# A change to a kernel

A Trainium2 kernel in raw Bass. Each change is traced through the code before it is run; then its result is given, and at the end why.

## The inputs

From the reference program:

~~~python
kernel_name = 'mk_decoder_postln_d2_seqx_r4_977c6f'
~~~

The reference program's inputs, by name, type and shape:

~~~text
x: float32 [8, 256, 512]
ctx_1024: float32 [8, 256, 256]
fside_BxSx2_0: float32 [8, 256, 2]
mask_BxS2_bf1: bool [8, 256]
L0_attn_Wq: float32 [512, 2048]
L0_attn_Wk: float32 [512, 512]
L0_attn_Wv: float32 [512, 512]
L0_attn_Wo: float32 [2048, 512]
L0_xattn_Wq: float32 [512, 2048]
L0_xattn_Wk: float32 [256, 1024]
L0_xattn_Wv: float32 [256, 1024]
L0_xattn_Wo: float32 [2048, 512]
L0_ffn_gate_w: float32 [8, 512]
L0_ffn_W: float32 [512, 512]
L0_ffn_atoms: float32 [64, 4096]
L0_ffn_expert_atom_weights: float32 [8, 64]
L0_ffn_importance: float32 [8, 4096]
L0_ffn_mask_idx: int32 [4096]
L1_attn_Wq: float32 [512, 512]
L1_attn_Wk: float32 [512, 128]
L1_attn_Wv: float32 [512, 128]
L1_attn_Wo: float32 [512, 512]
L1_xattn_Wq: float32 [512, 512]
L1_xattn_Wkv: float32 [256, 1024]
L1_xattn_Wout: float32 [512, 512]
L1_xattn_bout: float32 [512]
L1_ffn_SU_ug: float32 [512]
L1_ffn_SU_dp: float32 [2048]
L1_ffn_Wscale_ug: float32 [4096]
L1_ffn_Wscale_dp: float32 [512]
L1_ffn_W_up: float32 [2048, 512]
L1_ffn_W_gate: float32 [2048, 512]
L1_ffn_W_down: float32 [512, 2048]
~~~

## The kernel

This version passes the check below. Parts that the changes do not touch are left out, as marked.

~~~python
import numpy as np
import concourse.bass as bass
from concourse import mybir
from contextlib import ExitStack
FP32 = mybir.dt.float32
INT32 = mybir.dt.int32
FP32R = mybir.dt.float32r
BF16 = mybir.dt.bfloat16
ALU = mybir.AluOpType
ACT = mybir.ActivationFunctionType
AX = mybir.AxisListType
P = 128
BATCH, SEQ, DIM = 8, 256, 512
# ... lines 14 to 65 left out
        self.bank = [self.banks[i // 2][:, i % 2, :] for i in range(8)]
# ... lines 67 to 83 left out
        self.buf, self.size, self.at = buf, size, 0
# ... lines 85 to 154 left out
def attention_wide(nc, chip, w, groups, scale, wo_dram, load=None, ctx_dram=None, mask_dram=None, table=None):
    H, HD = 16, 128
# ... lines 157 to 159 left out
    PAIRS = H // 2
    NK, NV = groups // 2, TILES * KVW // 512
    NJ = NK + NV + PAIRS + 2 + (2 if cross else 0)
# ... lines 163 to 195 left out
    with c:
        s = {n: c.enter_context(nc.semaphore(f"{n}_{tag}")) for n in (
            "xs_ready", "proj_ready", "proj_copied",
            "scores_ready", "masked", "exp_ready", "probs_ready", "probsT_ready",
            "probsT_copied", "heads_ready", "heads_copied", "out_ready", "x_ready", "out_read", "ctx_loaded", "ctx_used", "mask_loaded", "bias_ready",
# ... lines 201 to 203 left out
        c.callback(clear_semaphores, nc, list(s.values()) + lo_made + w.semaphores())
        def queries_done(it, pair):
            return it * NJ + (NJ - 2 - PAIRS) + pair + 3
        block = c.enter_context(nc.Block())
        @block.sync
        def _(sp):
# ... lines 210 to 216 left out
            for slot in range(2):
                sp.wait_ge(lo_made[slot], PAIRS // 2)
# ... lines 219 to 228 left out
        def _(pool):
            for pair in range(PAIRS):
                cols, slot = slice(2 * pair * HD, 2 * (pair + 1) * HD), pair % 2
                whole, hi = w.wq_whole[:, :, cols], w.wq_hi[:, :, cols]
                if pair % (PAIRS // QCHUNKS) == 0:
                    pool.wait_ge(w.wq_loaded[pair * QCHUNKS // PAIRS], 16)
# ... lines 235 to 242 left out
            for slot in range(2):
                pool.wait_ge(lo_stored[slot], 16 * (PAIRS // 2))
            def read_back(it, sets):
                for pair in range(PAIRS):
                    pool.wait_ge(s["proj_ready"], queries_done(it, pair - 2) if pair >= 2 else queries_done(it - 1, pair + PAIRS - 2))
                    pool.dma_start(wq_lo[pair % 2][:, :, :], wq_lo_dram[pair, :, :, :]).then_inc(lo_there[pair % 2], 16)
                    if sets:
                        n = (it - 1) * PAIRS + pair
                        table.add_sets(pool, range(sets * n, sets * (n + 1)))
            WITH_SETS = 2 if table else 0
            for it in range(1, BATCH):
                read_back(it, SETS // (WITH_SETS * PAIRS) if it <= WITH_SETS else 0)
            for slot in range(2):
                pool.wait_ge(lo_there[slot], 16 * (PAIRS // 2) * (BATCH - 1))
        @block.tensor
        def _(pe):
# ... lines 259 to 267 left out
            def sequence(it):
# ... lines 269 to 304 left out
                def query(h):
                    nonlocal pair_bank
                    pair, i = divmod(h, 2)
                    if i == 0:
                        if isinstance(it, int):
                            pe.wait_ge(lo_made[pair % 2], pair // 2 + 1)
                        else:
                            pe.wait_ge(lo_there[pair % 2], (it - 1) * (16 * (PAIRS // 2)) + 16 * (pair // 2 + 1))
# ... lines 313 to 322 left out
                def scores(h):
                    pe.wait_ge(s["proj_copied"], it * NJ + (NJ - 2 - PAIRS) + h // 2 + 3)
# ... lines 325 to 341 left out
                def values(h):
                    pe.wait_ge(s["probsT_copied"], it * H + h + 1)
                    if h >= 1:
                        pe.wait_ge(s["heads_copied"], it * H + h)
                    g = h * groups // H
                    for k in range(TILES):
                        q0 = 0 if cross else k * P
                        last = pe.matmul(obank[:, (h % 2) * SEQ + q0:(h % 2 + 1) * SEQ], v[:, k, g * HD:(g + 1) * HD],
                                         probsT[:, h % 2, k * SEQ + q0:(k + 1) * SEQ],
                                         start=(k == 0), stop=(k == TILES - 1), skip_group_check=True)
                    last.then_inc(s["heads_ready"], 1)
                def output(h0, h1):
                    if h0 == 0:
                        pe.wait_ge(w.wo_loaded, 16)
                    pe.wait_ge(s["heads_copied"], it * H + h1)
# ... lines 357 to 362 left out
                for step in range(H + 6):
# ... lines 364 to 375 left out
                    if step >= 6:
                        values(step - 6)
# ... lines 378 to 385 left out
        def _(act):
# ... lines 387 to 395 left out
            with act.Fori(0, BATCH) as it:
# ... lines 397 to 418 left out
                for step in range(H + 5):
                    if step < H and step % 2 == 0:
                        evacuate(qT[:, step // 2 % 2, :])
                    if 1 <= step <= H:
# ... lines 423 to 428 left out
                        last.then_inc(s["exp_ready"], 1)
# ... lines 430 to 436 left out
                    if step >= 5:
                        h = step - 5
                        act.wait_ge(s["heads_ready"], it * H + h + 1)
                        copy(oT[:, h, :], obank[:, (h % 2) * SEQ:(h % 2 + 1) * SEQ]).then_inc(s["heads_copied"], 1)
        @block.vector
        def _(dve):
# ... lines 443 to 453 left out
            with dve.Fori(0, BATCH) as it:
# ... lines 455 to 460 left out
                for step in range(H + 4):
# ... lines 462 to 487 left out
                    if 1 <= step <= H:
                        h = step - 1
                        dve.wait_ge(s["exp_ready"], it * H + h + 1)
# ... lines 491 to 535 left out
def start(nc, chip, x_dram, const_dram, t, atoms_dram, mix_dram, importance_dram, index_dram, load_weights):
# ... lines 537 to 548 left out
    before = carve(SETS)
    earlier = big[:, 4096:4096 + SETS * P].rearrange("p (i s) -> p i s", i=SETS)
# ... lines 551 to 553 left out
    with c:
# ... lines 555 to 558 left out
        c.callback(clear_semaphores, nc, list(s.values()))
# ... lines 560 to 717 left out
def experts(nc, chip, t, gate_dram, w_dram, rotary):
# ... lines 719 to 725 left out
    at = DC * DIM
# ... lines 727 to 743 left out
    before = carve(NTILE + 1, EXPERTS)
# ... lines 745 to 760 left out
    with c:
        s = {n: c.enter_context(nc.semaphore(f"{n}_m")) for n in (
            "w_loaded", "gate_loaded", "chunk_used", "chunk_used2", "wT_ready", "wT_copied", "xs_ready",
            "xT_ready", "xT_copied", "logits_ready", "logits_read", "margin_ready", "exp_ready", "sent_ready",
# ... lines 765 to 792 left out
        def _(pe):
# ... lines 794 to 852 left out
            def slot_body(it, last_slots):
                for k in range(UNROLL):
                    if k + 1 < UNROLL:
                        turn_slot(it, k + 1)
                    elif not last_slots:
# ... lines 858 to 877 left out
        def _(act):
# ... lines 879 to 907 left out
            act.activation(d, d, ACT.Exp).then_inc(s["exp_ready"], 1)
# ... lines 909 to 934 left out
        def _(dve):
# ... lines 936 to 953 left out
            def pick(values, top, rank_top, chosen):
                dve.tensor_reduce(top, values, AX.X, ALU.max)
                dve.drain()
                dve.tensor_tensor(key, values, wide(top), ALU.is_equal)
# ... lines 958 to 1011 left out
            dve.wait_ge(s["exp_ready"], 1)
# ... lines 1013 to 1091 left out
NH, VW = 32, 32
# ... lines 1093 to 1095 left out
        self.bank, self.ready, self.engine, self.nth, self.free = {}, {}, {}, {}, {}
# ... lines 1097 to 1104 left out
def attention_narrow(nc, chip, rotary, self_weights, cross_weights, ctx_dram, bias_dram):
    ITEMS = 2 * BATCH
    PAIRS = NH // 2
    SCALE = 0.25
    ROWS = 3 * HW
    SLOT_PAIRS = 3
# ... lines 1111 to 1117 left out
    def step(n, at):
        f = n - 1 if n >= 1 else None
        g = n + 1 if n + 1 < ITEMS else None
        e = n + 2 if n + 2 < ITEMS else None
# ... lines 1122 to 1143 left out
    before = (order(0, ["xT0", "xT1", "k0", "k1", "v0", "v1", "kT00", "kT01", "q0", "kT10", "kT11", "q1"]
                    + [f"qT{t}{i}" for i in range(4) for t in range(TILES)] + list(range(PAIRS)) + ["negA"])
              + order(1, ["xT0", "xT1"]))
    after = order(ITEMS - 1, ["h0", "h2", "h1", "h3", "hT0", "hT1", "out0", "out1"])
    whole = before + [u for n in range(ITEMS) for at in range(PAIRS) for slot in step(n, at) for u in slot] + after
# ... lines 1149 to 1155 left out
    qT, kT = sb("qT", [P, 2, PAIRS, SEQ], FP32R), sb("kT", [P, 2, PAIRS, SEQ], FP32R)
# ... lines 1157 to 1161 left out
    probsT = sb("probsT", [P, SLOT_PAIRS, 2, 2 * SEQ])
# ... lines 1163 to 1175 left out
    with c:
        s = {n: c.enter_context(nc.semaphore(f"{n}_n")) for n in (
# ... lines 1178 to 1180 left out
            "negA_there", "negB_there", "scoresT_ready", "exp_ready", "values_ready", "heads_copied", "x_ready")}
        block = c.enter_context(nc.Block())
        @block.sync
        def _(sp):
# ... lines 1185 to 1189 left out
            for n in range(ITEMS):
# ... lines 1191 to 1197 left out
            sp.wait_ge(s["x_ready"], ITEMS)
# ... lines 1199 to 1219 left out
        def _(pe):
# ... lines 1221 to 1226 left out
                pe.wait_ge(s[f"prep_{uses.engine[name, n]}"], uses.nth[name, n])
            def four(b, block):
                for i in range(4):
                    last = pe.transpose(b[:, P * i:P * (i + 1)], block(i), chip.ident)
                return last
            def project(b, src, t, w, width, chunks):
                for cc in range(chunks):
                    last = pe.matmul(b[:, 0:width], src[:, cc, t * P:(t + 1) * P], w[:, cc, :],
                                     start=(cc == 0), stop=(cc == chunks - 1))
                return last
            def prepare(name, n):
                b = claim(name, n)
                if name in ("xT0", "xT1"):
                    if cross(n):
                        pe.wait_ge(s["x_ready"], batch_of(n) + 1)
                    j = int(name[2])
                    last = four(b, lambda i: x_tile(n, i % 2)[:, (2 * j + i // 2) * P:(2 * j + i // 2 + 1) * P])
                elif name == "ctxT":
                    pe.wait_ge(s["ctx_loaded"], 16 * (batch_of(n) + 1))
                    last = four(b, lambda i: ctx_sb[:, i % 2, i // 2 * P:(i // 2 + 1) * P])
                elif name in ("k0", "k1"):
                    if name == "k0":
                        read("ctxT" if cross(n) else "xT1", n)
                        pe.wait_ge(s["wk_cross_loaded" if cross(n) else "wk_loaded"], 16)
                    last = project(b, kv_src(n), int(name[1]), wk(n), kv_heads(n) * HW, kv_chunks(n))
                elif name in ("v0", "v1"):
                    if name == "v0":
                        pe.wait_ge(s["wv_cross_loaded" if cross(n) else "wv_loaded"], 16)
                    last = project(b, kv_src(n), int(name[1]), wv(n), kv_heads(n) * HW, kv_chunks(n))
                elif name in ("q0", "q1"):
                    if name == "q0":
                        read("xT1", n)
                        pe.wait_ge(s["wq_cross_loaded" if cross(n) else "wq_loaded"], 16)
                    last = project(b, xT, int(name[1]), wq, DIM, DC)
                elif name[0:2] in ("kT", "qT"):
                    t, n4 = int(name[2]), int(name[3])
                    pe.wait_ge(s["split"], 4 * n + (0 if name[0] == "k" else 2) + t + 1)
                    blocks = parts[:, t, :, :].rearrange("p (b two) w -> p b (two w)", two=2)
                    last = four(b, lambda i: blocks[:, 4 * n4 + i, :])
                else:
                    i = "AB".index(name[3])
                    pe.wait_ge(s["neg_ready"], 2 * n + i + 1)
                    for t in range(TILES):
                        last = pe.transpose(b[0:NH, t * P:(t + 1) * P],
                                            neg_hl[:, i, t, :, :].rearrange("p l h -> p (l h)"), chip.ident)
                last.then_inc(s["prep_ready"], 1)
            def first_scores(n, pair):
                if pair % 4 == 0:
                    read(f"qT0{pair // 4}", n)
                    read(f"qT1{pair // 4}", n)
                pe.wait_ge(s["scores_read"], n * PAIRS + pair)
                for t in range(TILES):
                    for h in (2 * pair, 2 * pair + 1):
                        q = qT[half(h, ROWS), n % 2, pair, t * P:(t + 1) * P]
                        if cross(n):
                            out, keys = score[:, h % 2, t * SEQ:(t + 1) * SEQ], SEQ
                        else:
                            out, keys = score[:, h % 2, t * P:t * P + (t + 1) * P], (t + 1) * P
                        last = pe.matmul(out, q, kT[half(h, ROWS), n % 2, key_block(n, h), 0:keys],
                                         start=(t == 0), stop=cross(n), skip_group_check=True)
                        if cross(n) and t == TILES - 1:
                            last.then_inc(s["scores_ready"], 1)
                if not cross(n):
                    for h in range(2):
                        pe.matmul(masked(score[:, h, :]), ident16[:, :], own16[:, :].unsqueeze(1).to_broadcast([P, 2, P]),
                                  start=False, stop=True, skip_group_check=True).then_inc(s["scores_ready"], 1)
            def second_scores(n, pair):
                if pair % 8 == 0:
                    pe.wait_ge(s["negA_there" if pair == 0 else "negB_there"], 64 * (n + 1))
                pe.wait_ge(s["exp_ready"], n * PAIRS + pair)
                for k in range(TILES):
                    for h in (2 * pair, 2 * pair + 1):
                        keys = kT[half(h, ROWS + 2), n % 2, key_block(n, h), k * P:(k + 1) * P]
                        q0 = 0 if cross(n) else k * P
                        last = pe.matmul(scoreT[:, h % 2, k * SEQ:(k + 1) * SEQ - q0], keys,
                                         qT[half(h, ROWS + 2), n % 2, pair, q0:SEQ],
                                         start=(k == 0), stop=cross(n), skip_group_check=True)
                        if cross(n) and k == TILES - 1:
                            last.then_inc(s["scoresT_ready"], 1)
                if not cross(n):
# ... lines 1307 to 1324 stand in the diff
                                         probsT[:, (n * PAIRS + h // 2) % SLOT_PAIRS, h % 2, k * SEQ:(k + 1) * SEQ - q0],
                                         start=(k == 0), stop=(k == TILES - 1), skip_group_check=True)
                        if k == TILES - 1:
                            last.then_inc(s["values_ready"], 1)
            def finish(name, n):
                b = claim(name, n)
                i = int(name[-1])
                if name[:-1] == "h":
                    pe.wait_ge(s["heads_copied"], 8 * n + 4 * (i % 2) + 4)
                    t = i // 2
                    last = four(b, lambda j: heads[:, 4 * (i % 2) + j, t * P:(t + 1) * P])
                elif name[:-1] == "hT":
                    read(f"h{2 + i}", n)
                    last = four(b, lambda j: heads_n[:, j % 2, (2 * i + j // 2) * P:(2 * i + j // 2 + 1) * P])
                else:
                    if i == 0:
                        read("hT1" if cross(n) else "h3", n)
                        pe.wait_ge(s["wo_cross_loaded" if cross(n) else "wo_loaded"], 16)
                    for j in range(DC):
                        if cross(n):
                            a = headsT[:, j, i * P:(i + 1) * P]
                        else:
                            a = heads_n[:, j % 2, 2 * i * P + j // 2:2 * (i + 1) * P:2]
                        last = pe.matmul(b[:, :], a, wo[:, j, :], start=(j == 0), stop=(j == DC - 1))
                last.then_inc(s["prep_ready"], 1)
            def emit(name, n):
                if isinstance(name, int):
                    first_scores(n, name)
                elif name[0] == "h" or name[0:3] == "out":
                    finish(name, n)
                else:
                    prepare(name, n)
            pe.wait_ge(s["consts_ready"], 1)
            for name, n in before:
                emit(name, n)
            for n in range(ITEMS):
                for at in range(PAIRS):
                    second_scores(n, at)
                    early, late = step(n, at)
# ... lines 1364 to 1375 stand in the diff
        def _(act):
            copy = lambda dst, src: act.activation(dst, src, ACT.Copy)
            flat = lambda a: a.rearrange("p a b -> p (a b)")
            def evacuate(name, n):
                act.wait_ge(s["prep_ready"], uses.ready[name, n])
                b = prep[uses.bank[name, n]]
                if name in ("xT0", "xT1"):
                    j = int(name[2])
                    last = copy(flat(xT[:, 2 * j:2 * j + 2, :]), b[:, :])
                elif name == "ctxT":
                    last = copy(flat(ctxT[:, :, :]), b[:, :])
                elif name in ("v0", "v1"):
                    last = copy(v[:, n % 2, int(name[1]), 0:kv_heads(n) * VP].rearrange("p (h w) -> p h w", w=VP)[:, :, 0:HW],
                                b[:, 0:kv_heads(n) * HW].rearrange("p (h w) -> p h w", w=HW))
                elif name[0:2] in ("kT", "qT"):
                    t, i = int(name[2]), int(name[3])
                    dst = (kT if name[0] == "k" else qT)[:, n % 2, 4 * i:4 * i + 4, t * P:(t + 1) * P]
                    last = copy(dst, b[:, :].rearrange("p (g q) -> p g q", g=4))
                elif name[0:3] == "neg":
                    i = "AB".index(name[3])
                    if n >= 1:
                        act.wait_ge(s[f"{name}_there"], 64 * n)
                    last = copy(negT[0:NH, i, :], b[0:NH, 0:SEQ])
                else:
                    j = int(name[2])
                    last = copy(flat(headsT[:, 2 * j:2 * j + 2, :]), b[:, :])
                last.then_inc(s["prep_act"], 1)
            def mine(ops):
                return [(x, n) for x, n in ops if isinstance(x, str) and uses.engine[x, n] == "act"]
            def exponentials(n, pair):
# ... lines 1406 to 1412 stand in the diff
            def keep_heads(n, quad):
                turn_ = n * 8 + quad
                act.wait_ge(s["values_ready"], 4 * (turn_ + 1))
                if n >= 1:
                    act.wait_ge(s["prep_ready"], uses.ready["h2" if quad < 4 else "h3", n - 1])
                col = turn_ % 2 * SEQ
                copy(heads[:, quad, :], hbank[:, col:col + SEQ]).then_inc(s["heads_copied"], 1)
            act.wait_ge(s["consts_ready"], 1)
            for name, n in mine(before):
                evacuate(name, n)
            for n in range(ITEMS):
                for at in range(PAIRS):
                    exponentials(n, at)
                    early, late = step(n, at)
                    for name, item in mine(early):
                        evacuate(name, item)
                    if at == 0 and n >= 1:
                        keep_heads(n - 1, 7)
                    elif at >= 2 and at % 2 == 0:
                        keep_heads(n, at // 2 - 1)
                    for name, item in mine(late):
                        evacuate(name, item)
            keep_heads(ITEMS - 1, 7)
            for name, n in mine(after):
                evacuate(name, n)
        @block.vector
        def _(dve):
            def take(name, n):
                dve.wait_ge(s["prep_ready"], uses.ready[name, n])
                return prep[uses.bank[name, n]]
            def rotate(name, n):
                t = int(name[1])
                q = name[0] == "q"
                heads_ = NH if q else kv_heads(n)
                width = heads_ * HW
                b = take(name, n)[:, 0:width].rearrange("p (h w) -> p h w", w=HW)
                if cross(n):
                    tile = batch_of(n) * TILES + t
                    cos, sin = rotary.cos[:, tile, :], rotary.sin[:, tile, :]
                else:
                    cos = chip.const[:, C_COS + HW * t:C_COS + HW * (t + 1)]
                    sin = chip.const[:, C_SIN + HW * t:C_SIN + HW * (t + 1)]
                wide = lambda a, w: a.unsqueeze(1).to_broadcast([P, heads_, w])
                r = rot[:, 0:width].rearrange("p (h w) -> p h w", w=HW)
                u = turn[:, 0:width].rearrange("p (h w) -> p h w", w=HW)
                dve.tensor_tensor(r, b, wide(cos, HW), ALU.mult)
                for i in range(2):
                    to, other = ((slice(i, HW, 2), slice(1 - i, HW, 2)) if cross(n) else
                                 (slice(8 * i, 8 * i + 8), slice(8 - 8 * i, 16 - 8 * i)))
                    last = dve.tensor_tensor(u[:, :, to], b[:, :, other], wide(sin[:, to], 8), ALU.mult)
                last.then_inc(s["prep_dve"], 1)
                dve.drain()
                dve.tensor_tensor(r, r, u, ALU.add)
                dve.drain()
                if q:
                    dve.wait_ge(s["prep_ready"], max(uses.ready[f"kT{t}{i}", n] for i in turns(n)))
                twice = r.unsqueeze(2).to_broadcast([P, heads_, 2, HW])
                if q or cross(n):
                    d = parts[:, t, :, :].rearrange("p h (a w) -> p h a w", w=HW)
                    hi, lo = d[:, :, 0:3:2, :] if q else d[:, :, 0:2, :], d[:, :, 1 if q else 2, :]
                    dve.tensor_copy(hi.bitcast(FP32R), twice)
                    dve.drain()
                    last = dve.tensor_tensor(lo, r, d[:, :, 0, :], ALU.subtract)
                else:
                    d = parts[:, t, 0:2 * heads_, :].rearrange("p (h c) (a w) -> p c h a w", c=2, w=HW)
                    for i in range(2):
                        dve.tensor_copy(d[:, i, :, 0:2, :].bitcast(FP32R), twice)
                    dve.drain()
                    for i in range(2):
                        last = dve.tensor_tensor(d[:, i, :, 2, :], r, d[:, 0, :, 0, :], ALU.subtract)
                last.then_inc(s["split"], 1)
                dve.drain()
            def maxima(n, pair):
                dve.wait_ge(s["scores_ready"], 2 * (n * PAIRS + pair + 1))
                at = pair // 8 * 16 + pair % 8
                if cross(n):
                    seen, to = score[:, :, :].rearrange("p h (t k) -> p h t k", t=TILES), mx[:, 0:TILES, at:at + 9:8]
                else:
                    seen, to = score[:, :, 0:3 * P].rearrange("p h (t k) -> p h t k", t=3), mx[:, :, at:at + 9:8]
                dve.tensor_reduce(to.rearrange("p t h -> p h t"), seen, AX.X, ALU.max).then_inc(s["scores_read"], 1)
# ... lines 1493 to 1520 left out
            def norm_stage(part, n):
# ... lines 1522 to 1527 left out
                elif part == 1:
# ... lines 1529 to 1534 left out
                elif part == 2:
# ... lines 1536 to 1542 left out
            def do(name, n):
                if isinstance(name, int):
                    maxima(n, name)
                elif uses.engine[name, n] == "dve":
                    if name[0] == "h":
                        normalise(name, n)
                    elif name[0:3] == "out":
# ... lines 1550 to 1566 left out
            for n in range(ITEMS):
                for at in range(PAIRS):
# ... lines 1569 to 1577 left out
            for part in range(4):
                norm_stage(part, ITEMS - 1)
# ... lines 1580 to 1958 left out
~~~

## The check

Each version is built for the chip and then run in the instruction-level simulator with its race detector on. The run must end, and the outputs must be finite and agree with the reference within bounds. A version can fail by a data race, a semaphore race, a deadlock, NaN or inf, wrong values, a read of memory that it has not written, or a refusal by the build. The simulator fills memory that was never written with NaN and refuses most reads of bytes that still belong to an earlier tile.

## Change 1, to the kernel above

~~~diff
--- before.py
+++ after.py
@@ -1307,18 +1307,19 @@
                     for h in range(2):
                         pe.matmul(masked(scoreT[:, h, :]), ident16[:, :], hide16[:, :].unsqueeze(1).to_broadcast([P, 2, P]),
                                   start=False, stop=True, skip_group_check=True).then_inc(s["scoresT_ready"], 1)
-            def values(n, quad):
+            def values(n, pair):
+                quad = pair // 2
                 turn_ = n * 8 + quad
-                if quad == 0:
+                if pair == 0:
                     read("v1", n)
-                pe.wait_ge(s["exp_ready"], n * PAIRS + 2 * quad + 2)
-                if turn_ >= 2:
+                pe.wait_ge(s["exp_ready"], n * PAIRS + pair + 1)
+                if turn_ >= 2 and pair % 2 == 0:
                     pe.wait_ge(s["heads_copied"], turn_ - 1)
                 col = turn_ % 2 * SEQ
                 for k in range(TILES):
                     q0 = 0 if cross(n) else k * P
-                    for i in range(4):
-                        h = 4 * quad + i
+                    for h in (2 * pair, 2 * pair + 1):
+                        i = h % 4
                         kv = h if cross(n) else h // 4
                         last = pe.matmul(hbank[VW * i:VW * (i + 1), col + q0:col + SEQ],
                                          v[:, n % 2, k, VP * kv:VP * kv + VW],
@@ -1364,12 +1365,12 @@
                     for name, item in early:
                         emit(name, item)
                     if at == 0 and n >= 1:
-                        values(n - 1, 7)
-                    elif at >= 2 and at % 2 == 0:
-                        values(n, at // 2 - 1)
+                        values(n - 1, PAIRS - 1)
+                    elif at >= 1:
+                        values(n, at - 1)
                     for name, item in late:
                         emit(name, item)
-            values(ITEMS - 1, 7)
+            values(ITEMS - 1, PAIRS - 1)
             for name, n in after:
                 emit(name, n)
         @block.scalar
@@ -1406,7 +1407,7 @@
                 act.wait_ge(s["scoresT_ready"], 2 * (n * PAIRS + pair + 1))
                 turn_ = n * PAIRS + pair
                 if turn_ >= SLOT_PAIRS:
-                    act.wait_ge(s["values_ready"], 4 * ((turn_ - SLOT_PAIRS) // 2 + 1))
+                    act.wait_ge(s["values_ready"], 2 * (turn_ - SLOT_PAIRS + 1))
                 cols = 2 * SEQ if cross(n) else SEQ + P
                 act.activation(probsT[:, turn_ % SLOT_PAIRS, :, 0:cols], scoreT[:, :, 0:cols], ACT.Exp, scale=SCALE)\
                    .then_inc(s["exp_ready"], 1)
~~~

### Trace

1. The hunks in order.
 - `values(n, quad)` becomes `values(n, pair)`, with `quad = pair // 2`. It touches `hbank`, `probsT`, `v`, and the waits on `exp_ready` and `heads_copied`.
 - The `exp_ready` target goes from `n*PAIRS + 2*quad + 2` to `n*PAIRS + pair + 1`. The `heads_copied` wait is kept only for even pairs.
 - The head loop runs over two heads instead of four, with `i = h % 4`.
 - The call site on `pe` now runs `values(n, at - 1)` at every `at >= 1`, and pair 15 at `at == 0` of the next item and after the last item.
 - In `exponentials` the `values_ready` target goes from `4*((turn_-3)//2+1)` to `2*(turn_-3+1)`.
 - `keep_heads` on `act` is unchanged.

2. Counts on `values_ready`. Each head increments once at `k == TILES - 1`, so a call gives 2 and a quad still gives 4. After pair 0 the value is 2, after pair 1 it is 4, after pair 15 it is 32, and after pair 255 of all 16 items it is 512. `keep_heads` waits for `4*(turn_+1)`: 4 for quad 0, 32 for quad 7, and 512 at the end. The targets agree, and PE is the only producer.

3. Is a `probsT` slot overwritten too early? `exponentials` with `turn_` 3 writes slot 0 after `values_ready >= 2`, which means both heads of pair 0 are done. At `turn_` 20 it writes slot 2 after 36, which means pairs 0 to 17 are done, and pair 17 was the slot's last reader. At `turn_` 255 it waits for 506, pairs 0 to 252. Matmuls complete in program order on PE, so the counts cover the reads. This closes.

4. Is each probability read after it is written? `values(n, pair)` waits for `exp_ready >= n*16 + pair + 1`, so the activation of exactly that pair has finished. Pair 0 gets 1, pair 7 gets 8, and pair 15 gets 16. At `pair == 0`, `read("v1", n)` still comes before the first use of `v`, now one step earlier. For item 0, v1 is in `before`. For later items the schedule lines are left out.

5. Can the queues lock? At `at = 3`, ACT needs `values_ready >= 2` from pair 0, which PE issues at `at = 1`. `keep_heads(n, 0)` on ACT at `at = 2` needs 4, which PE gives with pair 1 at `at = 2`, and that call needs only exp(1). PE at `at = 3` needs exp(2), which ACT issues before `keep_heads`. An even pair with `turn_ = 2` is pair 4 at `at = 5`. It needs `heads_copied >= 1`, given by `keep_heads(n, 0)` at ACT's `at = 2`. No cycle shows in the printed lines.

6. Accumulation flags. Pair 0 writes quadrants 0 and 1 of `hbank` and pair 1 writes quadrants 2 and 3. `start=(k == 0)` clears the bits of one bank in one quadrant, and the matching k=1 matmul follows in the same call. The other column half of that quadrant holds a finished group whose data stays. In the causal case k=0 covers all 256 columns and k=1 covers columns 128 to 255. The numbers are sound.

7. Does PE write `hbank` while ACT reads it? `col = turn_ % 2 * SEQ` gives columns 0 to 255 or 256 to 511. The two halves are 512 fp32, which is 2 KiB, one bank. The allocation line is left out, but the name and these extents fit one bank. The PSUM page of the Trainium skill says that TensorE writing and ScalarE reading the same bank in the same quadrant collide even at disjoint columns. So the question is whether each `copy(heads[...], hbank[...])` is ordered against the next turn's matmuls.

8. The old order for turn 1. `values(n, 1)` waited for `exp_ready >= n*16 + 4`, so exp(3) was done. On ACT the order is exp(2), `keep_heads(n, 0)`, exp(3). ScalarE is strict FIFO, and exp(3) stands behind the copy. The old wait therefore kept the copy of turn 0 ahead of the matmuls of turn 1. Across items, `values(n, 0)` waited for exp(1) of item n, behind `keep_heads(n-1, 7)`, which stands at `at = 0` after exp(0). At the item's end, quad 7 waited for exp(15), behind `keep_heads(n, 6)` at `at = 14`.

9. The new order for turn 1, item 0. PE at `at = 3` runs `second_scores(0, 3)`, which waits for `exp_ready >= 3`, then early work, then `values(0, 2)`, which also waits for 3. `turn_` is 1, so there is no `heads_copied` wait. exp(2) stands before `keep_heads(0, 0)` on ACT, so a value of 3 says nothing about the copy. The copy is released by `values_ready >= 4`, which comes after pair 1, so it can run while PE proceeds to pair 2. Pair 2 writes partitions 0 to 63, columns 256 to 511, while the copy reads partitions 0 to 127, columns 0 to 255 of the same bank.

10. A middle case and the last. Pair 8 has turn 4 and waits for `exp_ready >= 9` and `heads_copied >= 3`, which covers turns 0 to 2. The copy of turn 3 is in `keep_heads(0, 3)` at `at = 8` after exp(8), so it is not covered. In item 15, pair 14 has turn 127 and waits for `exp_ready >= 255` and `heads_copied >= 126`, turns 0 to 125. The copy of turn 126 follows exp 254 on ACT and is open again. The `exp_ready` wait of pair 0 of item 1 is for exp(0), which stands before the copy of turn 7. Within each item, every even pair after the first loses its order.

11. Could another wait restore it? `first_scores` waits for `scores_read` from `dve`, whose `maxima` needs only `scores_ready`. `claim` in the early work could wait for an ACT evacuation placed after the copy. Those schedule lines are left out, so it may close some steps, but no printed line makes it close all 127 turn changes. For odd pairs, such as pair 3 waiting for exp(3), the copy of the previous turn is covered. That part closes.

12. Forecast. Counts, slots, flags and deadlock all close. The fault is the lost order between `keep_heads` reading one half of `hbank` and the next even pair's matmuls writing the other half of the same bank and quadrants. The bytes are disjoint, so values would probably stay right where no collision is modelled. The expected first failure is a PSUM bank conflict reported as a data race. The remaining doubt is the left-out early work and whether a particular overlap is caught.

Verdict before the run: it fails with a data race (chance of passing: 15 in 100).

### Result

The version failed with a data race.

~~~text
PsumBankConflict: PSUM bank conflict (core 0): Activation READ(bank3) and the earlier PE WRITE(bank3) both use PSUM bank 7, partitions 0-31, and nothing orders them: the earlier instruction is PE instruction #7030 and engine Activation is only synchronized with PE instructions through #7013.
Prior Instruction I-6570 :  PE Matmult out=[dt.float32@bank3_set+896:[[1024, 32], [1, 128]]] in=[dt.float32@probsT_n_set+2304:[[3072, 128], [1, 128]], dt.float32@v_n_set+608:[[2360, 128], [1, 32]]] start_tensor_calc=False stop_tensor_calc=True tile_size=(128, 32) tile_position=(0, 0)  update:S[values_ready_n]++1
Current Instruction I-13816 : ACT Activation wait:S[values_ready_n]>=4 out=[dt.float32@heads_n_set:[[2048, 128], [1, 256]]] in=[dt.float32@bank3_set+512:[[1024, 128], [1, 256]], 0, 1, 0] func=ActivationFunctionType.Copy  update:S[heads_copied_n]++1
~~~

## Trying a fix

Step 9 found it: the ACT read at `bank3_set+512` is turn 0's copy, and the PE write at `+896` is head 4, k=1, of pair 2, columns 384 to 511. `values` must wait for the previous turn's copy, `heads_copied >= turn_`, before each even pair from turn 1 on.

~~~diff
--- before.py
+++ after.py
@@ -1314,6 +1314,6 @@
                     read("v1", n)
                 pe.wait_ge(s["exp_ready"], n * PAIRS + pair + 1)
-                if turn_ >= 2 and pair % 2 == 0:
-                    pe.wait_ge(s["heads_copied"], turn_ - 1)
+                if turn_ >= 1 and pair % 2 == 0:
+                    pe.wait_ge(s["heads_copied"], turn_)
                 col = turn_ % 2 * SEQ
                 for k in range(TILES):
~~~

Pair 2 now waits for one copy, pair 14 of item 15 for 127. Each copy stands one step earlier on ACT, and the `values_ready` count it needs comes from the preceding odd pair, so no cycle shows in the printed lines. The new risk is `keep_heads` waiting for `h2` or `h3` of the previous item: if a left-out schedule line emits one late in the step where PE now waits, the queues lock. That seems unlikely. Chance of passing: 85 in 100.

The patched version passed the check.

The patched version passed in simulation and was not run on a chip. The patch cures the fault: every turn from 1 on now waits for all earlier copies, and the two-head calls and finer `exp_ready` and `values_ready` counts stay. The overlap that it removes, of a copy with the next turn's first pair, is the fault itself; what stands behind the wait in TensorE's queue is held too. The lock over `h2` or `h3` that the forecast feared was a guess at left-out lines, and the run ended without one.

## Why change 1 failed

The deciding rule is in the PSUM page of the Trainium skill: ScalarE reading and TensorE writing the same bank and quadrant at once collide, even at disjoint columns. Before the change, the `exp_ready` target of `2 * quad + 2` protected these lines, through ScalarE's queue order. By that page an overlap on a chip raises an error and can corrupt the ScalarE read, so the results there can be wrong too.

The trace in hindsight. Steps 7 to 9 decided it and hold. Step 7 took one bank from the extents because the allocation was left out; the message confirms it. Step 11 left open whether the left-out `claim` calls order the turns. The failing run settles this for the turn 0 copy and pair 2 only. The later turns inside an item in step 10 remain likely: no run names them, and the patched version covers them with the same wait.

To carry over. When a change loosens a wait on one semaphore, check what else that wait ordered through the other engine's queue. For PSUM, do this per bank and quadrant, since two engines that access disjoint column halves of one bank in the same quadrant at once still collide.
